# A change to a kernel

A Trainium2 kernel in raw Bass. Each change is traced through the code before it is run; then its result is given, and at the end why.

## The inputs

The reference program's inputs, by name, type and shape:

~~~text
x: float32 [128, 64, 128]
ctx_1024: float32 [128, 64, 128]
mask_BxS2_ik0: int32 [128, 64]
mask_BxSxS2_bf1: bool [128, 64, 64]
L0_xattn_Wq: float32 [128, 128]
L0_xattn_bq: float32 [128]
L0_xattn_Wk: float32 [128, 128]
L0_xattn_bk: float32 [128]
L0_xattn_Wv: float32 [128, 128]
L0_xattn_bv: float32 [128]
L0_xattn_Wo: float32 [128, 128]
L0_xattn_bo: float32 [128]
L0_ffn_Wr: float32 [128, 16]
L0_ffn_br: float32 [16]
L0_ffn_W1: float32 [16, 128, 256]
L0_ffn_b1: float32 [16, 256]
L0_ffn_W2: float32 [16, 256, 128]
L0_ffn_b2: float32 [16, 128]
L1_xattn_Wq: float32 [128, 128]
L1_xattn_Wkv: float32 [128, 256]
L1_xattn_Wo: float32 [128, 128]
L1_ffn_up: float32 [8, 256, 128]
L1_ffn_gate: float32 [8, 256, 128]
L1_ffn_down: float32 [8, 128, 256]
L1_ffn_router: float32 [8, 128]
L1_ffn_w_up_s: float32 [256, 128]
L1_ffn_w_gate_s: float32 [256, 128]
L1_ffn_w_down_s: float32 [128, 256]
~~~

## The kernel

This version passes the check below. Parts that the changes do not touch are left out, as marked.

~~~python
from contextlib import ExitStack
import concourse.bass as bass
from concourse import mybir
F32 = mybir.dt.float32
BF16 = mybir.dt.bfloat16
I32 = mybir.dt.int32
U32 = mybir.dt.uint32
U8 = mybir.dt.uint8
ALU = mybir.AluOpType
ACT = mybir.ActivationFunctionType
AX = mybir.AxisListType
P = 128
B, S, C = 128, 64, 128
TILES = B * S // P
GROUPS = TILES // 2
GT = 2 * P
# ... lines 17 to 19 left out
H0, D0 = 16, 8
PAIRS = H0 // 2
STRIPS = 4
# ... lines 23 to 26 left out
SLOT = 2 * P
LEAD = 2
FINAL_ROW = 2 * C + 16
X_CHUNKS = 4
def needed(count):
    return not isinstance(count, int) or count > 0
def settle(eng, passed):
    eng.sem_inc(passed, 1)
def within(t, n):
    return not isinstance(t, int) or 0 <= t < n
def rounds(eng, body, n, first=1, last=1, start=0):
    for i in range(start, start + first):
        body(i)
    with eng.Fori(start + first, n - last) as i:
        body(i)
    for i in range(n - last, n):
        body(i)
def opening(nc, A, R):
    n = TILES // X_CHUNKS
    with ExitStack() as ctx:
        sem = lambda name: R.semaphore(nc, "op_" + name)
        R.x_loaded = [sem(f"x{c}") for c in range(X_CHUNKS)]
        w_loaded, made, own_ready, st_done = sem("w_loaded"), sem("made"), sem("own_ready"), sem("st_done")
        spread_ready, bias_done, sharp_made = sem("spread_ready"), sem("bias_done"), sem("sharp_made")
        R.later_loaded = sem("later_loaded")
# ... lines 52 to 56 left out
        first = [(R.w0[n][:, :], A["a0_" + n]) for n in ("wk", "wq", "wv", "wo")]
        first += [(R.bv[:, :], A["a0_bv"]), (R.bq[:, :], A["a0_bq"]), (R.bk[:, :], A["a0_bk"]), (R.pad_i[:, :], A["pad"])]
        first += [(R.bo[:, u, :], A["a0_bo"].partition_broadcast(P)) for u in range(2)]
        later = [(R.w1[n][:, :], A["a1_" + n]) for n in ("wq", "wk", "wv", "wo")]
        for tag, (wr, br) in R.router.items():
            later += [(wr[:, :], A[tag + "_wr"]), (br[:, :], A[tag + "_br"].partition_broadcast(P))]
        R.later = len(later)
        @block.sync
        def _(sp):
            for c in range(X_CHUNKS):
                tiles = slice(c * n, (c + 1) * n)
# ... lines 68 to 80 left out
        def _(pool):
# ... lines 82 to 85 left out
            chained(2, pool.affine_select(out=R.ident[:, :], in_=R.ident[:, :], compare_op=ALU.not_equal, fill=1.0,
                                          base=0, pattern=[[-1, P]], channel_multiplier=1))
# ... lines 88 to 93 left out
            for s in range(STRIPS):
                rows = slice(s * P // STRIPS, (s + 1) * P // STRIPS)
                for c in range(2):
                    first_row = c * P // STRIPS
                    chained(9 + 4 * s + 2 * c, pool.affine_select(
                        out=R.causal[rows, c, :], in_=R.causal[rows, c, :], compare_op=ALU.is_ge, fill=BIG,
                        base=first_row, pattern=[[-1, S]], channel_multiplier=1))
                    chained(10 + 4 * s + 2 * c, pool.affine_select(
                        out=R.pick[rows, c, :], in_=R.pick[rows, c, :], compare_op=ALU.not_equal, fill=1.0,
                        base=first_row, pattern=[[-1, S]], channel_multiplier=1))
            chained(25, pool.iota(R.count[:, :], pattern=[[1, R.count.shape[1]]], base=0, channel_multiplier=0))
            chained(26, pool.memset(R.vx0[:, :, :, :, :, :], 0.0))
            for h in range(2):
                rows = slice(h * S, (h + 1) * S)
# ... lines 108 to 133 left out
class Deviations:
    def __init__(self, nc, ctx, R, tag, first, last):
        sem = lambda name: R.semaphore(nc, f"{tag}_{name}")
        self.R, self.tiles = R, slice(first, last)
        self.half = ctx.enter_context(nc.sbuf_tensor(tag + "_half", [P, last - first], F32))
        self.link, self.var_done, self.sd_done, self.ready = sem("link"), sem("var_done"), sem("sd_done"), sem("rstd_ready")
    def first_half(self, dve):
        R, half, link, t = self.R, self.half, self.link, self.tiles
        mean = lambda k: R.stats[:, t, 3 * k + 1]
        m2 = lambda k: R.stats[:, t, 3 * k + 2]
        dve.tensor_tensor(R.mean[:, t], mean(0), mean(1), ALU.add).then_inc(link, 1)
        dve.tensor_tensor(half[:, :], mean(0), mean(1), ALU.subtract).then_inc(link, 1)
        dve.tensor_tensor(R.rstd[:, t], m2(0), m2(1), ALU.add).then_inc(link, 1)
        dve.wait_ge(link, 3)
        dve.tensor_scalar(R.mean[:, t], R.mean[:, t], 0.5, None, ALU.mult).then_inc(link, 1)
        dve.tensor_tensor(half[:, :], half[:, :], half[:, :], ALU.mult).then_inc(link, 1)
        dve.tensor_scalar(R.rstd[:, t], R.rstd[:, t], 1.0 / C, None, ALU.mult).then_inc(link, 1)
        dve.wait_ge(link, 6)
        dve.scalar_tensor_tensor(R.rstd[:, t], half[:, :], 0.25, R.rstd[:, t], ALU.mult, ALU.add).then_inc(self.var_done, 1)
    def second_half(self, dve):
        R, t = self.R, self.tiles
        dve.wait_ge(self.sd_done, 1)
        dve.reciprocal(R.rstd[:, t], R.rstd[:, t]).then_inc(self.ready, 1)
        dve.wait_ge(self.ready, 1)
    def on_scalar(self, act):
        t = self.tiles
        act.wait_ge(self.var_done, 1)
# ... lines 161 to 172 stand in the diff
    def passes(body, first=0, last=LAST):
        for i in range(first, last + 1):
            body(i // 2, i % 2, i // 2)
    with ExitStack() as ctx:
        sb = lambda name, shape, dt=F32: ctx.enter_context(nc.sbuf_tensor("a0_" + name, shape, dt))
        ps = lambda name, shape: ctx.enter_context(nc.psum_tensor("a0_" + name, shape, F32))
        sem = lambda name: R.semaphore(nc, "a0_" + name)
        x_sb, ident, w = R.x, R.ident, R.w0
        ctxT = sb("ctxT", [P, 2, GT])
        xn, xnT = sb("xn", [P, 2, C]), sb("xnT", [P, GT])
        qx, kx = sb("qx", [P, 2, GT]), sb("kx", [P, 2, PER, GT])
        vx = R.vx0
        mx, rec = sb("mx", [P, 2, H0]), sb("rec", [P, 2, H0])
        pr = sb("pr", [P, 2, H0, S])
        prT = sb("prT", [P, 2, PAIRS, P])
        ao, aoT = sb("ao", [P, 2, H0, D0]), sb("aoT", [P, GT])
        K = Ranks(nc, ctx, A, R, N, max(CHUNKS))
        DEV = Deviations(nc, ctx, R, "n0b", TILES // X_CHUNKS, TILES)
# ... lines 191 to 197 stand in the diff
        ps_o = ps("ps_o", [P, 512])
# ... lines 199 to 205 stand in the diff
        st0_done, slots_done, table_ready = sem("st0_done"), sem("slots_done"), sem("table_ready")
        xn_ready, xb_done, xk_done, xnT_ready, kx_ready = (sem(n) for n in ("xn_ready", "xb_done", "xk_done", "xnT_ready", "kx_ready"))
        qv_done, qv_ready = sem("qv_done"), sem("qv_ready")
        s_done, mx_done, d_ready, p_ready = sem("s_done"), sem("mx_done"), sem("d_ready"), sem("p_ready")
        t_done, t_evac, o_done = sem("t_done"), sem("t_evac"), sem("o_done")
# ... lines 211 to 217 stand in the diff
            def load(G, g):
                if needed(G - 1):
                    sp.wait_ge(qv_done, G - 1)
                sp.dma_start(ctxT[:, g, :], A["ctxT"][:, bass.ds(GT * G, GT)]).then_inc(loaded[g], 16)
            def body(i):
                for g in range(2):
                    load(2 * i + g, g)
            rounds(sp, body, NG // 2, last=0)
            K.load_weights(sp, shared=False)
            sp.wait_ge(R.later_loaded, 16 * R.later)
# ... lines 228 to 230 left out
        def _(pool):
            def bias(G):
                pool.wait_ge(xn_ready, 2 * G + 2)
                settle(pool, passed)
                pool.tensor_tensor(x_sb[:, bass.ds(2 * G, 2), :], x_sb[:, bass.ds(2 * G, 2), :], R.bo[:, :, :], ALU.add).then_inc(xb_done, 1)
            def inverse(D):
                pool.wait_ge(ag_done, D + 1)
                settle(pool, passed)
                pool.tensor_scalar(var[:, :], mv[:, :, 1], EPS, None, ALU.add).then_inc(var_ready, 1)
# ... lines 240 to 251 stand in the diff
            for h in range(2):
                pool.memset(R.vx1[h * S:(h + 1) * S, :, :, P + h], 1.0).then_inc(ones_made, 1)
            pool.wait_ge(ones_made, 4)
            pool.affine_select(out=R.earlier[:, :], in_=R.ones[:, :], compare_op=ALU.is_gt, fill=0.0,
                               base=0, pattern=[[1, P]], channel_multiplier=-1).then_inc(earlier_made, 1)
            pool.wait_ge(earlier_made, 1)
            pool.memset(R.kx1[:, :, :, :], 0.0).then_inc(earlier_made, 1)
            pool.wait_ge(earlier_made, 2)
# ... lines 260 to 263 left out
            def body(p, k, low):
                i = 2 * p + k
                if within(i + 2, NG):
# ... lines 267 to 283 stand in the diff
        @block.vector
        def _(dve):
            def norm(G):
                if needed(G):
                    dve.wait_ge(xk_done, G)
                for u in range(2):
                    dve.tensor_scalar(xn[:, u, :], x_sb[:, 2 * G + u, :], R.mean[:, bass.ds(2 * G + u, 1)], R.rstd[:, bass.ds(2 * G + u, 1)],
                                      ALU.subtract, ALU.mult).then_inc(xn_ready, 1)
            def statistics(g, k):
                dve.wait_ge(x_done, g + 1)
                settle(dve, passed)
                for u in range(2):
                    dve.bn_stats(st[:, 2 * k + u, :], x_sb[:, 2 * g + u, :]).then_inc(st_done, 1)
            def aggregate(D):
                dve.wait_ge(st_done, 4 * D + 4)
                settle(dve, passed)
                for m in range(4):
                    last = dve.bn_aggr(mv[:, m, :], st[:, m, :])
# ... lines 302 to 314 stand in the diff
                return t.rearrange("p (s j) -> p s j", s=STRIPS)
            def peak(i, u):
                dve.tensor_reduce(by_strip(mx[:, u, :]), scores(u), AX.X, ALU.max).then_inc(mx_done, 1)
            def below(i, u):
# ... lines 319 to 322 left out
                dve.tensor_tensor(pr[:, u, :, :].rearrange("p (s j) k -> p s j k", s=STRIPS), scores(u), peaks,
                                  ALU.subtract).then_inc(d_ready, 1)
            def shares(g):
                dve.wait_ge(o_done, g + 1)
                dve.reciprocal(rec[:, :, :], o_cols[:, :, :, D0]).then_inc(rec_done, 1)
                dve.wait_ge(rec_done, g + 1)
                dve.tensor_tensor(ao[:, :, :, :], o_cols[:, :, :, 0:D0],
                                  rec[:, :, :].rearrange("p u (h a) -> p u h a", a=1).broadcast_to([P, 2, H0, D0]),
                                  ALU.mult).then_inc(ao_ready, 1)
            def keep_logits(r):
                dve.wait_ge(l_done, r + 1)
                dve.tensor_tensor(K.logits[:, place(r), :], l_ps.rearrange("p (u e) -> p u e", u=2),
                                  br[:, :].rearrange("p (a e) -> p a e", a=1).broadcast_to([P, 2, E]), ALU.add).then_inc(l_ready, 1)
            def add_output(g):
                dve.wait_ge(y_done, g + 1)
                dve.wait_ge(xb_done, g + 1)
                dve.tensor_tensor(x_sb[:, bass.ds(2 * g, 2), :], y_ps, x_sb[:, bass.ds(2 * g, 2), :], ALU.add).then_inc(x_done, 1)
# ... lines 340 to 342 left out
            for t in range(n, TILES):
                if t % n == 0:
                    dve.wait_ge(R.x_loaded[t // n], 16)
                dve.bn_stats(R.stats[:, t, :], x_sb[:, t, :]).then_inc(st0_done, 1)
            dve.wait_ge(st0_done, TILES - n)
            DEV.first_half(dve)
            K.begin(dve)
            DEV.second_half(dve)
            def body(p, k, low):
# ... lines 352 to 360 stand in the diff
                    statistics(i - 2, k)
                if scored:
                    dve.wait_ge(s_done, i + 1)
                    peak(i, 0)
                if k == 1 and routed:
                    aggregate(p - 1)
                if scored:
# ... lines 368 to 388 stand in the diff
            dve.sem_inc(slots_done, 1)
            dve.wait_ge(table_ready, 1)
            K.keep_slots(dve, ps_s[0:1, 0, 0:2 * P])
        @block.scalar
        def _(act):
            def spread(G, g, heads):
                for j in heads:
                    last = act.activation(kx[:, g, j, :], ps_p[:, GT:2 * GT], ACT.Identity,
# ... lines 397 to 399 left out
            def turned(G):
                act.wait_ge(xk_done, G + 1)
                act.activation(xnT[:, :], ps_p[:, 0:GT], ACT.Copy).then_inc(xnT_ready, 1)
            def qv(G, g):
                act.wait_ge(qv_done, G + 1)
                for e in range(2):
                    rows = slice(e * S, (e + 1) * S)
                    act.activation(vx[rows, g, :, :, e, 0:D0], v_ps[rows], ACT.Copy)
                act.activation(qx[:, g, :], ps_p[:, 0:GT], ACT.Identity, bias=R.bq[:, 0:1]).then_inc(qv_ready, 1)
            def weigh(i, u):
                act.wait_ge(d_ready, 2 * i + u + 1)
                settle(act, passed)
                act.activation(pr[:, u, :, :], pr[:, u, :, :], ACT.Exp, scale=R.sharp[:, bass.ds(2 * i + u, 1)]).then_inc(p_ready, 1)
            def evacuate(i, u):
                for half in range(2):
                    js = slice(4 * half, 4 * half + 4)
                    act.wait_ge(t_done, 4 * i + 2 * u + half + 1)
                    act.activation(prT[:, u, js, :], ps_t[:, js, :], ACT.Copy).then_inc(t_evac, 1)
# ... lines 418 to 421 left out
            def body(p, k, low):
                i = 2 * p + k
                routed = 2 * low + k >= LATE and within(i - LATE, NG)
                if within(i - 1, NG):
                    weigh(i - 1, 1)
                if within(i + 1, NG):
                    turned(i + 1)
                    spread(i + 1, 1 - k, range(0, 1))
                if within(i - 1, NG):
                    evacuate(i - 1, 1)
                if within(i + 1, NG):
# ... lines 433 to 446 stand in the diff
        @block.tensor
        def _(pe):
            def proj_xk(G, g, use):
# ... lines 450 to 455 left out
                pe.matmul(ps_p[:, GT:2 * GT], w["wk"][:, :], ctxT[:, g, :], start=True, stop=True).then_inc(xk_done, 1)
            def proj_qv(G, g):
# ... lines 458 to 463 left out
                pe.matmul(ps_p[:, 0:GT], w["wq"][:, :], xnT[:, :], start=True, stop=True).then_inc(qv_done, 1)
            def scores(i, g):
# ... lines 466 to 468 left out
                at = [(slice(32 * s, 32 * s + 32), slice(b * S, (b + 1) * S), s) for s in range(STRIPS) for b in range(2)]
# ... lines 470 to 481 left out
            def turn(i, u):
                pe.wait_ge(p_ready, 2 * i + u + 1)
                for half in range(2):
                    if u == 0 and half == 0 and needed(i - LATE + 1):
                        pe.wait_ge(rT_ready, i - LATE + 1)
# ... lines 487 to 493 left out
            def weighted(i, u, g):
                if u == 0 and needed(i):
                    pe.wait_ge(x_done, i)
                if u == 0 and needed(i + 1 - LATE):
                    pe.wait_ge(l_ready, i + 1 - LATE)
                for half in range(2):
                    pe.wait_ge(t_evac, 4 * i + 2 * u + half + 1)
                    for b in range(2):
                        for j in range(4 * half, 4 * half + 4):
                            rows = slice(b * S, (b + 1) * S)
                            last = pe.matmul(ps_o[rows, 144 * u + 18 * j:144 * u + 18 * j + 18], prT[:, u, j, rows],
# ... lines 505 to 509 left out
            proj_xk(1, 1, 0)
            def body(p, k, low):
# ... lines 512 to 540 stand in the diff
                if within(i, NG):
                    turn(i, 0)
                if routed:
# ... lines 544 to 549 stand in the diff
                        pe.wait_ge(ao_ready, i)
                    else:
                        pe.wait_ge(x_done, NG)
# ... lines 553 to 558 stand in the diff
                        last = pe.matmul(y_ps[:, u, :], aoT[:, u * P:(u + 1) * P], w["wo"][:, :], start=True, stop=True)
                    last.then_inc(y_done, 1)
                if within(i + 2, NG):
                    proj_xk(i + 2, k, p + 1)
            passes(body)
            pe.wait_ge(slots_done, 1)
            for column in range(2):
                last = pe.matmul(ps_s[0:1, 0, column * P:(column + 1) * P], K.by_partition[:, column:column + 1], ident[:, :], start=True, stop=True)
            last.then_inc(table_ready, 1)
def layer1_attention(nc, A, R, N):
    NG, NB, K = GROUPS, 4, N.top
    AHEAD = 3
    with ExitStack() as ctx:
        sb = lambda name, shape, dt=F32: ctx.enter_context(nc.sbuf_tensor("a1_" + name, shape, dt))
        ps = lambda name, shape: ctx.enter_context(nc.psum_tensor("a1_" + name, shape, F32))
        sem = lambda name: R.semaphore(nc, "a1_" + name)
# ... lines 575 to 577 left out
        comb, mv = sb("comb", [P, 2, 2, 6]), sb("mv", [P, 2, 2, 2])
        log_var, rstd = sb("log_var", [P, 2, 2]), sb("rstd", [P, 2, 2])
# ... lines 580 to 589 left out
        ps_xk, ps_qv, ps_s, ps_t, ps_o, ps_a, ps_y = (ps(n, [P, 512]) for n in ("xk", "qv", "s", "t", "o", "a", "y"))
# ... lines 591 to 596 left out
        hide_ready, passed = sem("hide_ready"), sem("passed")
# ... lines 598 to 604 left out
        def _(sp):
            def body(i):
                for g in range(NB):
                    G = NB * i + g
                    if needed(G - NB + 1):
                        sp.wait_ge(hide_ready, G - NB + 1)
                    if needed(G - NB + 1):
                        sp.wait_ge(qv_done, G - NB + 1)
                    sp.dma_start(ctxT[:, g, :], A["ctxT"][:, bass.ds(GT * G, GT)]).then_inc(loaded[g], 16)
                    sp.dma_start(mask[:, g, :, :], A["mask"].rearrange("(t p) k -> p t k", p=P)[:, bass.ds(2 * G, 2), :]).then_inc(loaded[g], 16)
# ... lines 615 to 626 left out
        def _(dve):
# ... lines 628 to 671 left out
            def body(i):
# ... lines 673 to 727 left out
        def _(act):
# ... lines 729 to 733 left out
            def xk(G, m):
                act.wait_ge(xk_done, G + 1)
                act.activation(xnT[:, :], ps_xk[:, 0:GT], ACT.Copy).then_inc(xnT_ready, 1)
                for h in range(H1):
                    rows = slice(h * D1, (h + 1) * D1)
                    last = act.activation(kx[rows, m, h, :], ps_xk[rows, GT:2 * GT], ACT.Copy)
                last.then_inc(kx_ready, 1)
            def qv(G, g):
                act.wait_ge(qv_done, G + 1)
                act.activation(qT[:, g % 2, :], ps_qv[:, 0:GT], ACT.Copy)
                for h in range(H1):
                    rows = slice(h * S, (h + 1) * S)
                    last = act.activation(vx[rows, g, :, h * D1:(h + 1) * D1],
                                          ps_qv[rows, GT:2 * GT].rearrange("p (b d) -> p b d", b=4), ACT.Copy)
                last.then_inc(qv_ready, 1)
# ... lines 749 to 761 left out
            def body(i):
                for g in range(NB):
                    G, m = NB * i + g, g % 2
                    if within(G, NG):
                        masks(G, g, i)
                    if within(G + 2, NG):
                        deviation(G + 2, m)
                    if within(G - 2, NG):
                        if needed(G - 1):
                            act.wait_ge(aoT_done, G - 1)
                        act.activation(aoT[:, :], ps_a[:, 0:GT], ACT.Copy).then_inc(aoT_ready, 1)
                    if within(G - 1, NG):
                        if needed(G):
                            act.wait_ge(t_done, G)
                        act.activation(prT[:, :, :], ps_t[:, 0:GT].rearrange("p (u q) -> p u q", u=2), ACT.Copy).then_inc(prT_ready, 1)
                    if within(G + 1, NG):
                        qv(G + 1, (g + 1) % NB)
                    if within(G, NG):
                        act.wait_ge(d_ready, G + 1)
                        act.activation(pr[:, m, :, :, :], pr[:, m, :, :, :], ACT.Exp, scale=D1 ** -0.5).then_inc(p_ready, 1)
                    if within(G + 2, NG):
                        xk(G + 2, m)
# ... lines 784 to 786 left out
        def _(pe):
# ... lines 788 to 810 left out
            def body(i):
                for g in range(NB):
# ... lines 813 to 847 left out
                    if within(G - 1, NG):
# ... lines 849 to 852 left out
                        for u in range(2):
                            for b in range(2):
                                rows = slice(b * S, (b + 1) * S)
# ... lines 856 to 861 left out
def end_phase(nc, R):
    numbers = sorted(s.num for s in R.semaphores)
    first = 0
    for n in range(1, len(numbers) + 1):
        if n == len(numbers) or numbers[n] != numbers[n - 1] + 1:
            R.stale.append(range(numbers[first], numbers[n - 1] + 1))
            first = n
    for s in R.semaphores:
        nc.release_semaphore(s)
    R.semaphores = []
# ... lines 872 to 875 left out
    R.stale = []
class Routing:
    REGION = B * S + SLOT
    def __init__(self, nc, ctx, tag, experts, top, width, final=False):
        sb = lambda name, shape, dt=F32: ctx.enter_context(nc.sbuf_tensor(f"{tag}_{name}", shape, dt))
        self.tag, self.experts, self.top, self.width = tag, experts, top, width
        self.slots = TILES * P * top // SLOT + experts
        self.final, self.row = final, FINAL_ROW if final else C
        self.spare = experts * self.REGION if final else 0
        rows = experts * self.REGION + (SLOT if final else 0)
# ... lines 886 to 895 left out
        self.pos_i = sb("pos_i", [P, top, TILES], I32)
        self.shift = sb("shift", [P, experts])
        self.slot_e = sb("slot_e", [P, LEAD + self.slots], I32)
        self.slot_row = sb("slot_row", [P, self.slots], I32)
class Ranks:
    def __init__(self, nc, ctx, A, R, N, most):
        sb = lambda name, shape, dt=F32: ctx.enter_context(nc.sbuf_tensor(f"{N.tag}r_{name}", shape, dt))
# ... lines 903 to 909 stand in the diff
        self.chosen = sb("chosen", [P, most, E], BF16)
        self.e_f = sb("e_f", [P, E])
        self.start, self.base = sb("start", [P, E]), sb("base", [P, E])
        self.rank, self.prod = sb("rank", [P, most, E]), sb("prod", [P, most, E])
        self.cnt_i, self.tail = sb("cnt_i", [P, E], I32), sb("tail", [P, E], I32)
        self.need, self.ends, self.ends2 = (sb(n, [P, E]) for n in ("need", "ends", "ends2"))
# ... lines 916 to 920 left out
        self.ew_loaded, self.ws_loaded, self.link, self.kept = sem("ew_loaded"), sem("ws_loaded"), sem("link"), sem("kept")
        self.chosen_ready, self.ranked, self.read, self.routed = (sem(n) for n in ("chosen_ready", "ranked", "read", "routed"))
        self.sent, self.tail_ready, self.cleared = sem("sent"), sem("tail_ready"), sem("cleared")
    def load_weights(self, sp, shared):
        A, N, tag = self.A, self.N, self.N.tag
        WE = A[tag + "_w"].shape[2]
        loads = 0
        if shared:
            sp.dma_start(N.ws[:, 0:2 * FF], A[tag + "_ws"]).then_inc(self.ws_loaded, 16)
            sp.dma_start(N.ws[:, 2 * FF:], A[tag + "_wsd"]).then_inc(self.ws_loaded, 16)
        for e in range(N.experts):
            sp.dma_start(N.w[:, e, 0:WE], A[tag + "_w"][e]).then_inc(self.ew_loaded, 16)
# ... lines 933 to 937 left out
    def clear_tails(self, sp, blank):
        N = self.N
# ... lines 940 to 944 left out
        for first in range(0, N.experts, 4):
            rows = self.nc.values_load_multi_w_load_instructions(
# ... lines 947 to 952 left out
        N = self.N
# ... lines 954 to 959 left out
    def rank_matmuls(self, pe, rank_ps, c, n):
        pe.wait_ge(self.chosen_ready, c + 1)
        E, chosen = self.N.experts, self.chosen
        pe.matmul(rank_ps[:, 0:n, :], self.R.earlier[:, :], chosen[:, 0:n, :], start=True, stop=False, skip_group_check=True)
        for t in range(n):
            last = pe.matmul(rank_ps[:, t + 1:n + 1, :], self.R.ones[:, :], chosen[:, t:t + 1, :].broadcast_to([P, n - t, E]),
                             start=False, stop=(t == n - 1), skip_group_check=True)
        last.then_inc(self.ranked, 1)
    def step(self, dve, *instructions):
        for x in instructions:
            x.then_inc(self.link, 1)
        self.links += len(instructions)
        dve.wait_ge(self.link, self.links)
    def over_tiles(self, t, n):
        return t.rearrange("p (a e) -> p a e", a=1).broadcast_to([P, n, self.N.experts])
    def begin(self, dve):
        step, R, N, E = self.step, self.R, self.N, self.N.experts
# ... lines 977 to 980 left out
    def best_of(self, dve, first, places):
        tiles = list(enumerate(range(places.start, places.stop)))
        self.step(dve, *[dve.max(self.N.best[:, first + u, :], self.logits[:, t, :]) for u, t in tiles])
        self.step(dve, *[dve.max_index(self.index[:, t, :], self.N.best[:, first + u, :], self.logits[:, t, :]) for u, t in tiles])
    def choose(self, dve, first, n):
        step, N, tiles = self.step, self.N, slice(first, first + n)
        step(dve, dve.tensor_copy(self.index_f[:, 0:n, :], self.index[:, 0:n, 0:N.top]))
        step(dve, *[dve.tensor_tensor(N.hit[:, k, tiles, :], self.over_tiles(self.e_f[:, :], n),
                                      self.index_f[:, 0:n, k:k + 1].broadcast_to([P, n, N.experts]), ALU.is_equal) for k in range(N.top)])
        if N.top == 2:
# ... lines 991 to 1007 stand in the diff
        base, start, need, shift, cnt_i = self.base, self.start, self.need, self.shift, self.cnt_i
        dve.tensor_copy(self.tail[:, :], base[:, :]).then_inc(self.tail_ready, 1)
        step(dve.tensor_tensor(need[:, :], base[:, :], start[:, :], ALU.subtract))
        step(dve.tensor_scalar(cnt_i[:, :], need[:, :], float(SLOT - 1), None, ALU.add))
        step(dve.tensor_scalar(cnt_i[:, :], cnt_i[:, :], SLOT.bit_length() - 1, None, ALU.arith_shift_right))
        step(dve.tensor_copy(need[:, :], cnt_i[:, :]))
        step(dve.tensor_copy(self.ends[:, :], need[:, :]))
# ... lines 1015 to 1021 left out
    def slot_experts(self, dve):
        N, E = self.N, self.N.experts
        step = lambda *instructions: self.step(dve, *instructions)
# ... lines 1025 to 1031 left out
    def slot_rows(self, dve):
        N, E = self.N, self.N.experts
        step = lambda *instructions: self.step(dve, *instructions)
# ... lines 1035 to 1042 left out
    def slots_by_partition(self, dve):
        N, E, pair = self.N, self.N.experts, self.by_partition
        step = lambda *instructions: self.step(dve, *instructions)
# ... lines 1046 to 1054 left out
        N = self.N
        dve.tensor_copy(N.slot_e[0:1, LEAD:], turned[:, 0:N.slots])
        dve.tensor_copy(N.slot_row[0:1, :], turned[:, P:P + N.slots])
def route_and_share(nc, A, R, N):
    E = N.experts
    STEPS, FOUR, CHUNK, RING = TILES // 4, 4 * P, 16, 9
# ... lines 1061 to 1063 left out
    with ExitStack() as ctx:
        sb = lambda name, shape, dt=F32: ctx.enter_context(nc.sbuf_tensor(f"f1r_{name}", shape, dt))
        ps = lambda name, shape: ctx.enter_context(nc.psum_tensor(f"f1r_{name}", shape, F32))
        sem = lambda name: R.semaphore(nc, f"f1r_{name}")
        wr, br = R.router["f1"]
        K = Ranks(nc, ctx, A, R, N, CHUNK)
        D = Deviations(nc, ctx, R, "n3", 0, TILES)
        rows = K.xn_all
# ... lines 1072 to 1077 left out
        rank_ps = ps_r[:, 0:(CHUNK + 1) * E].rearrange("p (t e) -> p t e", e=E)
        made, blank_ready, ids_ready, away_ready = sem("made"), sem("blank_ready"), sem("ids_ready"), sem("away_ready")
        xn_ready, xT_done, xT_ready = sem("xn_ready"), sem("xT_done"), sem("xT_ready")
        l_done, l_ready = sem("l_done"), sem("l_ready")
# ... lines 1082 to 1125 left out
        def _(dve):
# ... lines 1127 to 1132 left out
            for G in range(GROUPS + 1):
                m = G % 2
                if G < STEPS:
                    dve.wait_ge(l_done, G + 1)
                    at = 4 * G % CHUNK
# ... lines 1138 to 1163 left out
        def _(pe):
# ... lines 1165 to 1178 left out
            def gate_and_up(G):
                m, at = G % 2, G % 2 * GT
# ... lines 1181 to 1210 left out
def experts(nc, A, R, N, gated, out=None):
    tag, NS = N.tag, N.slots
# ... lines 1213 to 1217 left out
    with ExitStack() as ctx:
        sb = lambda name, shape, dt=F32: ctx.enter_context(nc.sbuf_tensor(f"{tag}e_{name}", shape, dt))
        ps = lambda name, shape: ctx.enter_context(nc.psum_tensor(f"{tag}e_{name}", shape, F32))
        sem = lambda name: R.semaphore(nc, f"{tag}e_{name}")
        NB = 8 if N.final else 4
        x = sb("x", [P, NB, T, N.row])
        xT = sb("xT", [P, 2, SLOT])
        w = sb("w", [P, NB, W])
        hg = sb("hg", [P, HALVES, SLOT])
        hT = sb("hT", [P, 2, HALVES, SLOT])
# ... lines 1228 to 1233 stand in the diff
        STORES = T if N.final else 1
        ps_x, ps_y = [ps(f"ps_x{i}", [P, 512]) for i in range(2)], [ps(f"ps_y{i}", [P, 512]) for i in range(2)]
        ps_h = [ps(f"ps_h{i}", [P, H // P, SLOT]) for i in range(2)]
# ... lines 1237 to 1240 left out
        block = ctx.enter_context(nc.Block(no_gpsimd_drain=True))
# ... lines 1242 to 1244 left out
        def _(sp):
            def body(i):
                rows = table(N.slot_row[0:1, bass.ds(NB * i, NB)], NB, mybir.EngineType.SP, N.last_row)
                for n in range(NB):
                    J = NB * i + n
                    if needed(J - NB + 1):
                        sp.wait_ge(y_ready if N.final else xT_done, J - NB + 1)
                    sp.dma_start(x[:, n, :, :], N.rows_in[bass.ds(rows[n], SLOT), :].rearrange("(p u) c -> p u c", p=P)).then_inc(loaded[n], 16)
            rounds(sp, body, NS // NB, last=0)
# ... lines 1254 to 1260 stand in the diff
                    if N.final:
                        for u in range(T):
                            pool.indirect_dma_start(rows_of_out, bass.IndirectOffsetOnAxis(ap=ids[:, n, u:u + 1], axis=0), y[:, n, u, :], None,
# ... lines 1264 to 1274 stand in the diff
        def _(dve):
            def weights(J, n, e):
                if needed(J - NB + 1):
# ... lines 1278 to 1280 left out
                dve.tensor_copy(w[:, n, :], N.w[:, bass.ds(e, 1), :].rearrange("p a c -> p (a c)")).then_inc(w_ready, 1)
            def body(i):
                ahead = min(NB, NS - NB * i - LEAD) if isinstance(i, int) else NB
                if ahead > 0:
                    e = table(N.slot_e[0:1, bass.ds(NB * i + 2 * LEAD, ahead)], ahead, mybir.EngineType.DVE, N.experts - 1)
                for n in range(NB):
                    J, m = NB * i + n, n % 2
                    if gated and within(J, NS):
                        dve.wait_ge(g_ready, J + 1)
                        if needed(J - 1):
                            dve.wait_ge(y_done, J - 1)
                        dve.tensor_tensor(hT[:, m, :, :], ps_h[m][:, 0:HALVES, :], hg[:, :, :], ALU.mult).then_inc(h_ready, 1)
                    if within(J - 1, NS):
                        l = (n - 1) % NB
                        if needed(J):
                            dve.wait_ge(y_done, J)
                        if needed(16 * STORES * (i if n else i - 1)):
                            dve.wait_ge(stored[l], 16 * STORES * (i if n else i - 1))
                        results = ps_y[1 - m][:, 0:SLOT].rearrange("p (u c) -> p u c", c=C)
                        if N.final:
                            dve.tensor_copy(ids[:, l, :], x[:, l, :, 2 * C])
                            dve.tensor_tensor(y[:, l, :, :], results, x[:, l, :, C:2 * C], ALU.add).then_inc(y_ready, 1)
                        else:
                            bias = w[:, l, B2:B2 + C].rearrange("p (a c) -> p a c", a=1).broadcast_to([P, T, C])
                            dve.tensor_tensor(y[:, l, :, :], results, bias, ALU.add).then_inc(y_ready, 1)
                    if within(J + LEAD, NS):
                        weights(J + LEAD, (n + LEAD) % NB, e[n])
            first = table(N.slot_e[0:1, LEAD:2 * LEAD], LEAD, mybir.EngineType.DVE, N.experts - 1)
# ... lines 1309 to 1321 left out
        def _(act):
# ... lines 1323 to 1328 left out
            def body(i):
                for n in range(NB):
                    J, m = NB * i + n, n % 2
                    if within(J + 1, NS):
                        turned(J + 1, 1 - m)
                    act.wait_ge(h_done, J + 1)
                    if gated:
                        if needed(J):
                            act.wait_ge(h_ready, J)
                        act.activation(hg[:, :, :], ps_h[m][:, HALVES:2 * HALVES, :], ACT.Silu).then_inc(g_ready, 1)
                    else:
                        if needed(J - 1):
                            act.wait_ge(y_done, J - 1)
                        for j in range(HALVES):
                            last = act.activation(hT[:, m, j, :], ps_h[m][:, j, :], ACT.Gelu, bias=w[:, n, B1 + j:B1 + j + 1])
                        last.then_inc(h_ready, 1)
            rounds(act, body, NS // NB)
        @block.tensor
        def _(pe):
# ... lines 1348 to 1356 left out
            def body(i):
                for n in range(NB):
                    J, m = NB * i + n, n % 2
                    if within(J + 1, NS):
                        turn(J + 1, (n + 1) % NB, i + (n + 1) // NB)
                    if within(J, NS):
                        pe.wait_ge(xT_ready, J + 1)
                        pe.wait_ge(w_ready, J + 1)
                        if needed(J - 1):
                            pe.wait_ge(h_ready, J - 1)
                        for j in range(H // P):
                            last = pe.matmul(ps_h[m][:, j, :], w[:, n, j * P:(j + 1) * P], xT[:, m, :], start=True, stop=True)
                        last.then_inc(h_done, 1)
                    if within(J - 1, NS):
                        l = (n - 1) % NB
                        if needed(J):
                            pe.wait_ge(h_ready, J)
                        if needed(J - 2):
                            pe.wait_ge(y_ready, J - 2)
                        for u in range(T):
                            for j in range(HALVES):
                                last = pe.matmul(ps_y[1 - m][:, u * P:(u + 1) * P], hT[:, 1 - m, j, u * P:(u + 1) * P],
                                                 w[:, l, H + j * C:H + (j + 1) * C], start=(j == 0), stop=(j == HALVES - 1))
                        last.then_inc(y_done, 1)
# ... lines 1381 to 1384 left out
        sb = lambda name, shape, dt=F32: ctx.enter_context(nc.sbuf_tensor(name, shape, dt))
        self.semaphores, self.stale = [], []
        self.x = sb("x_sb", [P, TILES, C])
        self.stats = sb("stats", [P, TILES, 6])
        self.mean, self.rstd = sb("mean", [P, TILES]), sb("rstd", [P, TILES])
        self.ident = sb("ident", [P, P])
# ... lines 1391 to 1440 left out
def program(nc, A, out):
    with ExitStack() as ctx:
        R = Resident(nc, ctx, A)
# ... lines 1444 to 1452 stand in the diff
        with ExitStack() as layer:
            N = Routing(nc, layer, "f1", E1, 1, 2 * FF + HALVES * C, final=True)
            route_and_share(nc, A, R, N)
            experts(nc, A, R, N, gated=True, out=out)
        end_phase(nc, R)
# ... lines 1458 to 1461 left out
def kernel(**inputs):
# ... lines 1463 to 1466 left out
    A = {n[3:]: nc.dram_tensor(n, a.shape, mybir.dt.from_np(a.dtype), kind="ExternalInput").ap() for n, a in arrays.items()}
# ... lines 1468 to 1471 left out
~~~

## The check

Each version is built for the chip and then run in the instruction-level simulator with its race detector on. The run must end, and the outputs must be finite and agree with the reference within bounds. A version can fail by a data race, a semaphore race, a deadlock, NaN or inf, wrong values, a read of memory that it has not written, or a refusal by the build. The simulator fills memory that was never written with NaN and refuses most reads of bytes that still belong to an earlier tile. The race detector takes semaphore waits and drains, with what follows from them, as order. Queue order serves between TensorE's matmuls and transposes, except in the row-tile case below; on another engine it does not order a compute instruction's write after an earlier compute instruction's read, whatever the distance. It also counts as data races, when nothing orders them, two engines on one PSUM bank and 32-partition quadrant, reads included; two matmuls from different row tiles of one tiling mode into one bank and quadrant; and two Pool instructions in which different Q7 cores both read or both write the same 16 partitions, the cores being counted from each operand's start partition. A wait on an engine's compute instruction covers its earlier compute instructions. Most reads of SBUF or PSUM bytes last written under another tensor's name are refused, padding included.

## Change 1, to the kernel above

~~~diff
--- before.py
+++ after.py
@@ -161,12 +161,13 @@
         act.activation(self.R.rstd[:, t], self.R.rstd[:, t], ACT.Sqrt, bias=self.R.eps[:, 0:1]).then_inc(self.sd_done, 1)
 def layer0_attention(nc, A, R, N):
     NT, NG, E = TILES, GROUPS, N.experts
-    CHUNKS = [8] * 7 + [4, 4]
+    CHUNKS = [8] * 6 + [4] * 4
     FIRST = [sum(CHUNKS[:c]) for c in range(len(CHUNKS) + 1)]
     LATE = 3
     CHOOSES = {FIRST[c + 1] // 2 - 1 + LATE: c for c in range(len(CHUNKS))}
-    RANKS = {i + 2: c for i, c in CHOOSES.items()}
-    LAST = NG + LATE + 1
+    RANKED = [i + 2 if i < NG else i + 1 for i in CHOOSES]
+    PLACES = [i + 1 if i <= NG else i for i in RANKED]
+    LAST = NG + LATE
     assert FIRST[-1] == NT
     def place(G):
         return slice(2 * G - max(f for f in FIRST if f <= 2 * G), 2 * G + 2 - max(f for f in FIRST if f <= 2 * G))
@@ -191,7 +192,7 @@
         (wr, br) = R.router["f0"]
         st, mv = sb("st", [P, 4, 6]), sb("mv", [P, 4, 2])
         var, rstd = sb("var", [P, 4]), sb("rstd", [P, 4])
-        xn2, xnT2 = sb("xn2", [P, 2, C]), sb("xnT2", [P, GT])
+        xnT2 = sb("xnT2", [P, GT])
         ps_s = ps("ps_s", [P, STRIPS, 512])
         ps_t = ps("ps_t", [P, PAIRS, P])
         ps_p = ps("ps_p", [P, 512])
@@ -199,7 +200,8 @@
         o_cols = ps_o[:, 0:2 * H0 * (D0 + 1)].rearrange("p (u h c) -> p u h c", u=2, c=D0 + 1)
         l_ps = ps_o[:, 2 * H0 * (D0 + 1):2 * H0 * (D0 + 1) + 2 * E]
         y_ps = ps_o[:, 0:GT].rearrange("p (u c) -> p u c", u=2)
-        rank_ps = ps_t[:, PAIRS // 2:, :].rearrange("p j q -> p (j q)")[:, 0:(max(CHUNKS) + 1) * E].rearrange("p (t e) -> p t e", e=E)
+        first_rank = 2 * H0 * (D0 + 1) + 2 * E
+        rank_ps = ps_o[:, first_rank:first_rank + (max(CHUNKS) + 1) * E].rearrange("p (t e) -> p t e", e=E)
         v_ps = ps_p[:, GT:2 * GT].rearrange("p (b j d) -> p b j d", b=4, d=D0)
         loaded = [sem(f"loaded{g}") for g in range(2)]
         passed, ones_made, earlier_made, zeros_made = sem("passed"), sem("ones_made"), sem("earlier_made"), sem("zeros_made")
@@ -211,7 +213,7 @@
         rec_done, ao_ready, aoT_done, aoT_ready = sem("rec_done"), sem("ao_ready"), sem("aoT_done"), sem("aoT_ready")
         y_done, x_done = sem("y_done"), sem("x_done")
         st_done, ag_done, var_ready, rstd_ready = sem("st_done"), sem("ag_done"), sem("var_ready"), sem("rstd_ready")
-        xn2_ready, x2_done, rT_done, rT_ready, l_done, l_ready = (sem(n) for n in ("xn2_ready", "x2_done", "rT_done", "rT_ready", "l_done", "l_ready"))
+        rT_done, rT_ready, l_done, l_ready = (sem(n) for n in ("rT_done", "rT_ready", "l_done", "l_ready"))
         block = ctx.enter_context(nc.Block(no_gpsimd_drain=True))
         @block.sync
         def _(sp):
@@ -240,12 +242,6 @@
                 pool.wait_ge(var_ready, D + 1)
                 settle(pool, passed)
                 pool.tensor_tensor(rstd[:, :], var[:, :], R.minus_half[:, :], ALU.pow).then_inc(rstd_ready, 1)
-            def second(r):
-                t = bass.ds(2 * r, 2)
-                pool.wait_ge(xn2_ready, 2 * r + 2)
-                settle(pool, passed)
-                pool.tensor_tensor(x_sb[:, t, :], x_sb[:, t, :], xn2[:, :, :], ALU.add).then_inc(x2_done, 1)
-                pool.tensor_copy(K.xn_all[:, t, :], xn2[:, :, :]).then_inc(K.kept, 1)
             pool.memset(R.vx1[:, :, :, :], 0.0).then_inc(ones_made, 1)
             pool.memset(R.ones[:, :], 1.0).then_inc(ones_made, 1)
             pool.wait_ge(ones_made, 2)
@@ -267,17 +263,15 @@
                     bias(i + 2)
                 if k == 1 and low >= 1 and within(i - LATE, NG):
                     inverse(p - 1)
-                if 2 * low + k >= LATE and within(i - LATE, NG):
-                    second(i - LATE)
             MOST, sent = 3, 0
             for i in range(LAST + 2):
-                if i <= LAST:
-                    body(i // 2, i % 2, i // 2)
-                ranked = [FIRST[c + 1] for at, c in RANKS.items() if at < i]
-                tiles = min(MOST, max(ranked, default=0) - sent)
+                placed = [FIRST[c + 1] for c in range(len(CHUNKS)) if PLACES[c] < i]
+                tiles = min(MOST, max(placed, default=0) - sent)
                 for t in range(sent, sent + tiles):
                     K.send(pool, max(c for c in range(len(CHUNKS)) if FIRST[c] <= t), t, t + 1)
                 sent += tiles
+                if i <= LAST:
+                    body(i // 2, i % 2, i // 2)
             for t in range(sent, TILES):
                 K.send(pool, max(c for c in range(len(CHUNKS)) if FIRST[c] <= t), t, t + 1)
             pool.wait_ge(K.sent, 16 * TILES * N.top)
@@ -302,13 +296,11 @@
                 last.then_inc(ag_done, 1)
             def second_norm(r, D, k):
                 dve.wait_ge(rstd_ready, D + 1)
-                if needed(r):
-                    dve.wait_ge(rT_done, r)
-                    dve.wait_ge(K.kept, r)
                 for u in range(2):
                     m = 2 * (1 - k) + u
-                    dve.tensor_scalar(xn2[:, u, :], x_sb[:, 2 * r + u, :], mv[:, m, 0:1], rstd[:, m:m + 1],
-                                      ALU.subtract, ALU.mult).then_inc(xn2_ready, 1)
+                    last = dve.tensor_scalar(K.xn_all[:, 2 * r + u, :], x_sb[:, 2 * r + u, :], mv[:, m, 0:1], rstd[:, m:m + 1],
+                                             ALU.subtract, ALU.mult)
+                last.then_inc(K.kept, 1)
             def scores(u):
                 return ps_s[:, :, u * PER * S:(u + 1) * PER * S].rearrange("p s (j k) -> p s j k", j=PER)
             def by_strip(t):
@@ -352,9 +344,6 @@
                 i = 2 * p + k
                 scored, added = within(i, NG), within(i - 1, NG)
                 routed = 2 * low + k >= LATE and within(i - LATE, NG)
-                if LATE < i <= NG + LATE:
-                    dve.wait_ge(l_ready, i - LATE)
-                    K.best_of(dve, 2 * (i - LATE - 1), place(i - LATE - 1))
                 if within(i + 2, NG):
                     norm(i + 2)
                 if within(i - 2, NG):
@@ -368,21 +357,29 @@
                     below(i, 0)
                 if routed:
                     second_norm(i - LATE, p - 2 + k, k)
-                if isinstance(i, int) and i in RANKS:
-                    c = RANKS[i]
-                    K.positions(dve, rank_ps, c, FIRST[c], CHUNKS[c])
                 if added:
                     shares(i - 1)
                 if scored:
                     peak(i, 1)
                     below(i, 1)
+                if LATE < i <= NG + LATE:
+                    dve.wait_ge(l_ready, i - LATE)
+                    K.best_of(dve, 2 * (i - LATE - 1), place(i - LATE - 1))
+                if i - 1 in CHOOSES:
+                    c = CHOOSES[i - 1]
+                    K.choose(dve, FIRST[c], CHUNKS[c])
+                for c in range(len(CHUNKS)):
+                    if PLACES[c] == i != RANKED[c]:
+                        K.places(dve, c, FIRST[c], CHUNKS[c])
                 if added:
                     add_output(i - 1)
                 if routed:
                     keep_logits(i - LATE)
-                if i - 1 in CHOOSES:
-                    c = CHOOSES[i - 1]
-                    K.choose(dve, FIRST[c], CHUNKS[c])
+                for c in range(len(CHUNKS)):
+                    if RANKED[c] == i:
+                        K.read_ranks(dve, rank_ps, c, CHUNKS[c])
+                    if PLACES[c] == i == RANKED[c]:
+                        K.places(dve, c, FIRST[c], CHUNKS[c])
             passes(body)
             K.starts(dve)
             K.slots_by_partition(dve)
@@ -433,14 +430,14 @@
                     spread(i + 1, 1 - k, range(1, PER))
                 if within(i, NG):
                     weigh(i, 0)
-                if within(i + 1, NG):
-                    qv(i + 1, 1 - k)
                 if routed:
                     act.wait_ge(rT_done, i - LATE + 1)
                     act.activation(xnT2[:, :], ps_t[:, 0:2, :].rearrange("p v q -> p (v q)"), ACT.Copy).then_inc(rT_ready, 1)
                 if within(i - 1, NG):
                     act.wait_ge(aoT_done, i)
                     act.activation(aoT[:, :], ps_t[:, 4:6, :].rearrange("p v q -> p (v q)"), ACT.Copy).then_inc(aoT_ready, 1)
+                if within(i + 1, NG):
+                    qv(i + 1, 1 - k)
                 if within(i, NG):
                     evacuate(i, 0)
             passes(body)
@@ -512,29 +509,27 @@
                 i = 2 * p + k
                 r = i - LATE
                 routed = 2 * low + k >= LATE and within(r, NG)
-                ranks = isinstance(i, int) and i in RANKS
                 if within(i, NG):
                     scores(i, k)
+                if i - 1 in RANKED and not within(i - 1, NG):
+                    pe.wait_ge(K.read, RANKED.index(i - 1) + 1)
                 if within(i - 1, NG):
                     turn(i - 1, 1)
+                    if i - 1 in RANKED:
+                        pe.wait_ge(K.read, RANKED.index(i - 1) + 1)
                     weighted(i - 1, 0, 1 - k)
+                    if i in RANKED:
+                        K.rank_matmuls(pe, rank_ps, RANKED.index(i), CHUNKS[RANKED.index(i)])
                     weighted(i - 1, 1, 1 - k)
                 if within(i + 1, NG):
                     proj_qv(i + 1, 1 - k)
-                if ranks:
-                    if RANKS[i] == 0:
-                        pe.wait_ge(earlier_made, 1)
-                        pe.wait_ge(R.later_loaded, 16 * R.later)
-                    K.rank_matmuls(pe, rank_ps, RANKS[i], CHUNKS[RANKS[i]])
                 if routed:
-                    pe.wait_ge(xn2_ready, 2 * r + 2)
+                    pe.wait_ge(K.kept, r + 1)
                     for v in range(2):
-                        last = pe.transpose(ps_t[:, v, :], xn2[:, v, :], ident[:, :])
+                        last = pe.transpose(ps_t[:, v, :], K.xn_all[:, 2 * r + v, :], ident[:, :])
                     last.then_inc(rT_done, 1)
                 if within(i - 1, NG):
                     pe.wait_ge(ao_ready, i)
-                    if ranks:
-                        pe.wait_ge(K.read, RANKS[i] + 1)
                     for u in range(2):
                         last = pe.transpose(ps_t[:, 4 + u, :], ao[:, u, :, :].rearrange("p h d -> p (h d)"), ident[:, :])
                     last.then_inc(aoT_done, 1)
@@ -544,6 +539,7 @@
                     pe.wait_ge(rT_ready, r + 1)
                     if r == 0:
                         pe.wait_ge(R.later_loaded, 16 * R.later)
+                        pe.wait_ge(earlier_made, 1)
                     if needed(r):
                         pe.wait_ge(l_ready, r)
                     if within(i - 1, NG):
@@ -553,6 +549,9 @@
                     for v in range(2):
                         last = pe.matmul(l_ps[:, v * E:(v + 1) * E], xnT2[:, v * P:(v + 1) * P], wr[:, :], start=True, stop=True)
                     last.then_inc(l_done, 1)
+                if i in RANKED and not within(i - 1, NG):
+                    pe.wait_ge(l_ready, min(r + 1, NG))
+                    K.rank_matmuls(pe, rank_ps, RANKED.index(i), CHUNKS[RANKED.index(i)])
                 if within(i - 1, NG):
                     pe.wait_ge(aoT_ready, i)
                     for u in range(2):
@@ -903,7 +902,7 @@
         sem = lambda name: R.semaphore(nc, f"{N.tag}r_{name}")
         E, K = N.experts, N.top
         self.nc, self.A, self.R, self.N, self.links = nc, A, R, N, 0
-        self.xn_all = sb("xn_all", [P, TILES, N.row])
+        self.xn_all = sb("xn_all", [P, TILES, N.row]) if N.final else N.xn_all
         self.logits = sb("logits", [P, most, E])
         self.index = sb("index", [P, most, 8], U32)
         self.index_f = sb("index_f", [P, most, K])
@@ -991,17 +990,21 @@
             dve.tensor_tensor(self.chosen[:, 0:n, :], N.hit[:, 0, tiles, :], N.hit[:, 1, tiles, :], ALU.add).then_inc(self.chosen_ready, 1)
         else:
             dve.tensor_copy(self.chosen[:, 0:n, :], N.hit[:, 0, tiles, :]).then_inc(self.chosen_ready, 1)
-    def positions(self, dve, rank_ps, c, first, n):
+    def read_ranks(self, dve, rank_ps, c, n):
+        dve.wait_ge(self.ranked, c + 1)
+        self.step(dve, dve.tensor_tensor(self.rank[:, 0:n, :], rank_ps[:, 0:n, :], self.over_tiles(self.base[:, :], n), ALU.add))
+        self.step(dve, dve.tensor_tensor(self.base[:, :], rank_ps[:, n, :], self.base[:, :], ALU.add))
+        dve.sem_inc(self.read, 1)
+    def places(self, dve, c, first, n):
         step, N, tiles = self.step, self.N, slice(first, first + n)
-        dve.wait_ge(self.ranked, c + 1)
-        step(dve, dve.tensor_tensor(self.rank[:, 0:n, :], rank_ps[:, 0:n, :], self.over_tiles(self.base[:, :], n), ALU.add))
-        step(dve, dve.tensor_tensor(self.base[:, :], rank_ps[:, n, :], self.base[:, :], ALU.add))
-        dve.sem_inc(self.read, 1)
         for k in range(N.top):
             step(dve, dve.tensor_tensor(self.prod[:, 0:n, :], N.hit[:, k, tiles, :], self.rank[:, 0:n, :], ALU.mult))
             step(dve, dve.tensor_reduce(N.pos[:, k, tiles], self.prod[:, 0:n, :], AX.X, ALU.add))
             step(dve, dve.tensor_copy(N.pos_i[:, k, tiles], N.pos[:, k, tiles]))
         dve.sem_inc(self.routed, 1)
+    def positions(self, dve, rank_ps, c, first, n):
+        self.read_ranks(dve, rank_ps, c, n)
+        self.places(dve, c, first, n)
     def starts(self, dve):
         E = self.N.experts
         step = lambda *instructions: self.step(dve, *instructions)
@@ -1228,6 +1231,7 @@
         y = sb("y", [P, NB, T, C])
         if not N.final:
             prod, moved, place_link = sb("prod", [P, TILES, N.experts]), sb("moved", [P, TILES]), sem("place_link")
+            x2_done = sem("x2_done")
         if N.final:
             ids = sb("ids", [P, NB, T], I32)
             rows_of_out = out.rearrange("p t c -> (p t) c")
@@ -1254,7 +1258,7 @@
         @block.gpsimd
         def _(pool):
             clear_stale(pool, R)
-            def body(i):
+            def body(i, summed):
                 for n in range(NB):
                     J = NB * i + n
                     pool.wait_ge(y_ready, J + 1)
@@ -1264,11 +1268,20 @@
                                                     bounds_check=B * S - 1, oob_is_err=False).then_inc(stored[n], 16)
                     else:
                         pool.dma_start(N.rows_out[bass.ds(SLOT * J, SLOT), :].rearrange("(p u) c -> p u c", p=P), y[:, n, :, :]).then_inc(stored[n], 16)
+                        if summed and n % 2 == 1:
+                            t = bass.ds(NB * i + n - 1, 2)
+                            pool.tensor_tensor(R.x[:, t, :], R.x[:, t, :], N.xn_all[:, t, :], ALU.add).then_inc(x2_done, 1)
             if N.final:
                 for i in range(NS // NB):
-                    body(i)
+                    body(i, False)
             else:
-                rounds(pool, body, NS // NB)
+                SUMS = TILES // NB
+                body(0, True)
+                with pool.Fori(1, SUMS) as i:
+                    body(i, True)
+                with pool.Fori(SUMS, NS // NB) as i:
+                    body(i, False)
+                pool.wait_ge(x2_done, GROUPS)
             for n in range(NB):
                 pool.wait_ge(stored[n], 16 * STORES * (NS // NB))
         @block.vector
@@ -1444,9 +1457,11 @@
         opening(nc, A, R)
         with ExitStack() as layer:
             N = Routing(nc, layer, "f0", E0, 2, FF + HALVES * C + HALVES + C)
-            layer0_attention(nc, A, R, N)
-            end_phase(nc, R)
-            experts(nc, A, R, N, gated=False)
+            with ExitStack() as rows:
+                N.xn_all = rows.enter_context(nc.sbuf_tensor("f0_xn_all", [P, TILES, C], F32))
+                layer0_attention(nc, A, R, N)
+                end_phase(nc, R)
+                experts(nc, A, R, N, gated=False)
             end_phase(nc, R)
             layer1_attention(nc, A, R, N)
         end_phase(nc, R)
~~~

### Trace

1. Hunks in order.
- Constants: `CHUNKS` becomes six 8s and four 4s; `RANKS` gives way to `RANKED` and `PLACES`; `LAST` drops from 36 to 35.
- `xn2`, `xn2_ready`, `x2_done` and Pool's `second` go.
- `rank_ps` moves from the second bank of `ps_t` into `ps_o`.
- Pool's sends follow `PLACES` and come before `body`.
- `second_norm` writes `K.xn_all` and increments `K.kept`.
- DVE order: `best_of`, `choose`, `places`, `read_ranks` move.
- ACT: `qv` moves below the `xnT2` and `aoT` copies.
- PE: the rank matmuls and `K.read` waits move; transposes read `K.xn_all`; the `earlier_made` wait moves to `r == 0`.
- `xn_all` for f0 is allocated in `program` and lives through `experts`, where Pool adds it into `R.x`.

2. Schedule. TILES = 64, NG = 32. FIRST = 0, 8, ..., 48, 52, 56, 60, 64. `CHOOSES` keys: 6, 10, 14, 18, 22, 26, 28, 30, 32, 34. `RANKED` = 8, 12, 16, 20, 24, 28, 30, 32, 33, 35. `PLACES` = 9, 13, 17, 21, 25, 29, 31, 33, 33, 35. `choose` runs at trips 7, 11, ..., 27, 29, 31, 33, 35. All fall within `LAST` = 35. `best_of` runs for trips 4 to 35, covering groups 0 to 31. Every chunk is chosen, ranked and placed once.

3. `ps_o` layout. `o_cols` takes 2·16·9 = 288 columns, `l_ps` 288 to 288+2E, `rank_ps` a further 9E. The total 288+11E fits 512 for E ≤ 20. E0 is left out; `slots` = 64 + E must fit the 128 columns of `keep_slots`, which allows more, so this stays open. The `l_ps` and `rank_ps` columns are disjoint from `y_ps` (0:256), but all share one bank.

4. PE rank write against DVE readers of that bank, trip i ≤ 32. The Trainium skill, PSUM — Partial Sum Buffer, states that two engines on one bank and quadrant collide even at disjoint columns. `rank_matmuls` follows `weighted(i - 1, 0)`, which waits `x_done ≥ i-1` (`add_output` of trip i-1) and `l_ready ≥ i-3`. At i = 8 that is `l_ready ≥ 5`, raised by `keep_logits(4)` at trip 7. `read_ranks` of trip i-1 is covered by the `K.read` wait placed before `weighted`. The next DVE reader, `shares(i-1)`, waits `o_done ≥ i`; its increment lies in left-out lines 505 to 509, and the count of one per group puts it after both halves, behind the rank matmuls in PE order. Closed on that reading.

5. Written-bits. The first rank matmul has `start=True` and clears the bits of the whole bank. The `weighted` matmuls have their flags in left-out lines, and those flags decide whether a group is open across the rank matmuls; as printed, `weighted(…, 0)` and `weighted(…, 1)` write separate columns, so no sum is carried from one to the other. Inside the rank group the first matmul writes slots 0:n; slot n finds its bits clear and is overwritten by t = 0. No other `start=True` comes between. Data survives the later logit and `y_ps` matmuls, which clear bits only.

6. `read_ranks` against PE writes. At trip i ≤ 32 it follows `add_output(i-1)` and `keep_logits(i-3)`, whose waits on `y_done` and `l_done` cover all PE writes to `ps_o` in that trip. The next PE write: for i ≤ 31 `weighted` after `K.read`. For i = 32, PE trip 33 has `within(32, NG)` false and waits `K.read ≥ 8` at the top. Trip 34 waits `K.read ≥ 9`. Closed.

7. Tail trips. Trip 33: PE logits for r = 30, then `l_ready ≥ min(31, 32)` = 31, raised by `keep_logits(30)` at DVE trip 33; `chosen_ready ≥ 9` comes from `choose(8)` earlier in that DVE trip. `keep_logits(30)` needs `l_done ≥ 31`, issued before that PE wait. No cycle. Trip 35: `l_ready ≥ 32`, `chosen_ready ≥ 10`, then `read_ranks(9)` and `places(9)`. Ends.

8. `rank` buffer. Trip 33 in DVE order: the first loop runs `places(7)` (33 == i, `RANKED[7]` = 32), then `read_ranks(8)` overwrites `rank`, then `places(8)`. Each `step` waits on `link`, so the write follows the read. `routed` counts in chunk order.

9. `chosen` reuse. `choose(8)` at trip 33 overwrites what rank 7 read; `read_ranks(7)` at trip 32 waited `ranked ≥ 8`. `choose(7)` at 31 follows `read_ranks(6)` at 30; `choose(6)` at 29 follows `read_ranks(5)` at 28. Held each time.

10. `logits` reuse. `keep_logits(i-3)` writes slot `place(i-3)` after `best_of` read `place(i-4)` with `link` waits. `best_of` rewriting `index` at trip i+1 follows `choose`'s stepped copy. `best_of` waits `l_ready ≥ i-3`, raised the trip before.

11. Waits that left with the removed blocks. `rT_done ≥ r` and `K.kept ≥ r` guarded reuse of `xn2`; `xn_all` rows are written once, so none is needed. `aggregate` overwriting `mv` after `second_norm` reads it: is the write ordered after the read on DVE? `second_norm` at trip 4 reads `mv` (D = 0); `aggregate(1)` at trip 5 writes it. Between them `keep_logits(1)` waits `l_done ≥ 2`, which follows PE's `K.kept ≥ 2` wait. `rstd` on Pool follows `ag_done`, so it inherits that chain. `x_sb` tiles read by `second_norm` are no longer written by Pool in this phase.

12. `K.kept` keeps its meaning: one increment per group, `last` covering both writes. `K.send` is left out; its waits on `kept` and `routed` are met by the same counts.

13. Can Pool's earlier send block DVE? At trip i Pool sends chunks with `PLACES[c] < i`, placed in DVE trip ≤ i-1. DVE trip i-1 needs from Pool `xb_done ≥ i-1` and `rstd_ready` from `inverse` of an odd trip ≤ i-1, both issued earlier. At i = 34, `places(8)` needs `inverse(15)` at Pool trip 33, already issued. No cycle.

14. `earlier_made`. `r == 0` is trip 3, before the first rank at trip 8. Two increments exist, but Pool waits for 1 before the second, on the `R.kx1` memset, unchanged.

15. ACT reorder. `qv(i+1)` now follows copies waiting `rT_done` and `aoT_done`. PE issues those after `proj_qv`, needing only `K.kept` and `ao_ready` from DVE, which depend on `s_done` and `o_done`, not on `qv_ready` of this trip. PE's users of `qv_ready` sit in left-out lines and come later in PE order. `ps_t` bank 0: ACT's `xnT2` copy still precedes `turn(i, 0)` through `rT_ready ≥ i-2` = r+1. Bank 1 lost its DVE reader and the matching wait together.

16. `experts` sums. NB = 4, SUMS = 16; i = 0 adds tiles 0:2 and 2:4, i = 15 adds 60:62 and 62:64: 32 increments, matching `x2_done ≥ GROUPS`. The second `Fori` starts at 16. Operands are SBUF from partition 0, legal on Pool, and consecutive adds touch different tiles with cores aligned. `f0_xn_all` keeps its name across phases. Whether left-out lines of the non-final `experts` touch `R.x` cannot be read; the printed ones do not.

17. Space. `xn_all` adds 64·128·4 = 32 KiB per partition during f0 `experts`, whose printed buffers come to a few tens of KiB, well under what attention held beside the same 32 KiB. The full total cannot be formed.

18. Weighing. No certain fault. The riskiest new access is `rank_ps` sharing the `ps_o` bank, closed by the `K.read` waits, `weighted`'s `x_done` and `l_ready` waits, and `l_ready ≥ min(r + 1, NG)`. Residual risks, in order: a bank race through unprinted lines, then space or E too large. The forecast is a pass.

Verdict before the run: it passes the check (chance of passing: 72 in 100).

### Result

The version passed the check. It also gave the right result on a Trainium2 chip.

## Why change 1 passed

A near version failed with a data race:

~~~text
RaceCondition: Single-core race (core 0)
WRITE(a1_ctxT) without proper synchronization with prior op READ(f0_xn_all) which is Pool instruction #259, but this WRITE is only synchronized with Pool instructions through #232. The current op is SDMA packets on HWDGE queue of SP (qSPDynamicHW) engines 0,1,2,3,4,5,6,7,8,9,10,11,12,13,14,15 (#172 on engine 0).
Prior Instruction I-8024 :  PL TensorTensor out=[dt.float32@x_sb_set:R[Pool_tmp_8029][[8192, 128], [1, 256]]] in=[dt.float32@x_sb_set:R[Pool_tmp_8029][[8192, 128], [1, 256]], dt.float32@f0_xn_all_set:R[Pool_tmp_8031][[8192, 128], [1, 256]]] op=AluOpType.add  update:S[f0e_x2_done]++1
[cut]
~~~

From that version to this one:

~~~diff
--- before.py
+++ after.py
@@ -1282,4 +1282,5 @@
                 with pool.Fori(SUMS, NS // NB) as i:
                     body(i, False)
+                pool.wait_ge(x2_done, GROUPS)
             for n in range(NB):
                 pool.wait_ge(stored[n], 16 * STORES * (NS // NB))
~~~

The exposed place was the end of the f0 `experts` phase. The change adds Pool instructions that read `N.xn_all`, 16 trips of 2 adds, which makes 32 increments of `x2_done`. `f0_xn_all` is released when `with ExitStack() as rows:` closes, and the message shows `a1_ctxT` of `layer1_attention` taking those bytes.

The block is `nc.Block(no_gpsimd_drain=True)`, and the closing waits on `stored[n]` count store DMAs, not the adds. The check's rule decides the case: semaphore waits and drains give order, and a Pool read is not ordered before a later write without them. The Trainium skill, PSUM — Partial Sum Buffer, agrees that a sequencer step waits for dispatch of earlier instructions, not for their completion.

`pool.wait_ge(x2_done, GROUPS)` holds Pool until all 32 adds have completed. The step that carries this to SP, likely the block's end, is not printed.

Without that line, the message names `WRITE(a1_ctxT)` on SP's queue against `READ(f0_xn_all)`, I-8024, the add that updates `f0e_x2_done`. It is Pool #259, and the write was ordered only through #232. The `ctxT` load also stands in the original kernel, where `experts` had no Pool add and `xn_all` was released with the attention phase. The near version on a chip: not run.

The trace in hindsight. Steps 4 to 9 closed the `ps_o` bank and tail-trip risks, and their counts recount correctly. Step 16 matched 32 increments to `x2_done ≥ GROUPS` but did not ask what the wait protects. Step 18 therefore missed the reuse of `f0_xn_all` by `a1_ctxT`.

Step 11 is false in "no longer written by Pool in this phase": `bias` still writes those `x_sb` tiles earlier, ordered through `xb_done`.

Steps 4, 5, 12, 15 and 16 rested on left-out lines, and step 17 on a guessed total. The pass settles that `rank_ps` fits in `ps_o`, that SBUF suffices, and that the detector found no race through the unprinted lines.

To carry over. When a change adds Pool compute instructions to a block opened with `no_gpsimd_drain=True`, check that a wait for the full count or an explicit drain covers them before the block ends. Waits on store DMAs do not cover them, and the next phase may load into the released buffer.
